# A change to a kernel

A Trainium2 kernel in raw Bass. Each change is traced through the code before it is run; then its result is given, and at the end why.

## The inputs

From the reference program:

~~~python
kernel_name = 'mk_conv_attn_hybrid_d2_conv_nhwc128_8b78d5'
~~~

The reference program's inputs, by name, type and shape:

~~~text
x: float32 [4, 32, 128, 128]
L0_conv_key_w: float32 [1, 16, 16, 9, 2]
L0_conv_key_skip_w: float32 [1, 16]
L0_conv_key_skip_b: float32 [16]
L0_conv_query_w: float32 [1, 16, 16, 9, 2]
L0_conv_query_skip_w: float32 [1, 16]
L0_conv_query_skip_b: float32 [16]
L0_conv_value_w: float32 [1, 16, 16, 9, 2]
L0_conv_value_skip_w: float32 [1, 16]
L0_conv_value_skip_b: float32 [16]
L0_conv_proj_w: float32 [16, 1, 32, 17, 2]
L0_conv_proj_skip_w: float32 [16, 1]
L0_conv_proj_skip_b: float32 [1]
L0_conv_norm1_g: float32 [1]
L0_conv_norm1_b: float32 [1]
L0_conv_attn_norm_g: float32 [1]
L0_conv_attn_norm_b: float32 [1]
L0_conv_norm2_g: float32 [1]
L0_conv_norm2_b: float32 [1]
L0_conv_mixer_w1: float32 [1, 1, 32, 17, 2]
L0_conv_mixer_skip_w1: float32 [1, 1]
L0_conv_mixer_skip_b1: float32 [1]
L0_conv_mixer_norm_g1: float32 [1]
L0_conv_mixer_norm_b1: float32 [1]
L0_conv_mixer_w2: float32 [1, 1, 32, 17, 2]
L0_conv_mixer_skip_w2: float32 [1, 1]
L0_conv_mixer_skip_b2: float32 [1]
L0_conv_mixer_norm_g2: float32 [1]
L0_conv_mixer_norm_b2: float32 [1]
L0_conv_mixer_out_g: float32 [1]
L0_conv_mixer_out_b: float32 [1]
L1_attn_rotation_params: float32 [16384]
L1_attn_entangle_params: float32 [16384]
L1_attn_Wq: float32 [128, 128]
L1_attn_Wk: float32 [128, 128]
L1_attn_Wv: float32 [128, 128]
L1_ffn_router_w: float32 [128, 8]
L1_ffn_router_b: float32 [8]
L1_ffn_expert_w: float32 [8, 128, 128]
L1_ffn_expert_b: float32 [8, 128]
~~~

## The kernel

This version passes the check below. Parts that the changes do not touch are left out, as marked.

~~~python
from contextlib import ExitStack
import numpy as np
import concourse.bass as bass
from concourse import mybir
F32 = mybir.dt.float32
F32R = mybir.dt.float32r
F16 = mybir.dt.float16
ALU = mybir.AluOpType
ACT = mybir.ActivationFunctionType
AX = mybir.AxisListType
P = 128
NB, NT, NH, NW = 4, 32, 128, 128
# ... lines 13 to 29 left out
SEQ = NT * NH
KT = SEQ // P
QC = 512
NQC = SEQ // QC
# ... lines 34 to 84 left out
        self.before, self.per = self.n, per
# ... lines 86 to 96 left out
def semaphores(nc, held, stage, names):
    made = {n: nc.alloc_semaphore(f"{stage}_{n}") for n in names.split()}
    held.extend(made.values())
    return Names(made)
def memory(nc, ctx, where):
# ... lines 102 to 117 left out
    with ExitStack() as l0:
# ... lines 119 to 148 left out
        m.half = sb(l0, "half_inverse", [P, 2, GRP * NW])
# ... lines 150 to 171 left out
    with ExitStack() as l1:
        m.kH = sb(l1, "keys_high", [P, SEQ], F32R)
        m.kL = sb(l1, "keys_low", [P, SEQ], F32R)
        m.v = sb(l1, "values", [P, KT, 2 * D + 2], F16)
# ... lines 176 to 186 left out
        m.rden = sb(l1, "reciprocals", [P, 8])
        m.sums = sb(l1, "softmax_sums", [P, 4])
# ... lines 189 to 205 left out
def stage_tokens(nc, held, m, ins, tok, const):
    s = semaphores(nc, held, "tokens", "tables x weights cleared scalars v sums averaged added rooted stored ready")
# ... lines 208 to 210 left out
    with nc.Block() as block:
# ... lines 212 to 225 left out
        def _(act):
# ... lines 227 to 250 left out
            act.wait_ge(s.added, 1)
            act.activation(m.spare[:, 320:352], m.spare[:, 320:352], ACT.Sqrt).then_inc(s.rooted, 1)
            act.wait_ge(s.added, 2)
# ... lines 254 to 258 left out
        def _(pe):
            pe.wait_ge(s.tables, 32)
            pe.wait_ge(s.sums, 1)
            pe.matmul(m.ps[0][:, 0:32], m.batch, m.spare[:, 192:224], start=True, stop=True).then_inc(s.averaged, 1)
            pe.wait_ge(s.sums, 2)
            pe.matmul(m.ps[1][:, 0:32], m.batch, m.spare[:, 352:384], start=True, stop=True).then_inc(s.averaged, 1)
        @block.vector
        def _(vec):
# ... lines 267 to 272 left out
            with vec.Fori(0, 32) as g:
                c.enter(g, 1)
                c.step(vec.bn_stats(gs[:, g, :], m.a[:, :, bass.ds(g * 4, 4)]))
            c.leave(32)
            vec.tensor_tensor(two, gs[:, :, 1], gs[:, :, 4], ALU.add).then_inc(s.sums, 1)
# ... lines 278 to 284 left out
            vec.scalar_tensor_tensor(out=var, in0=var, scalar=1.0 / 512, in1=work, op0=ALU.mult, op1=ALU.add)\
                .then_inc(s.sums, 1)
            vec.wait_ge(s.averaged, 2)
            vec.tensor_scalar(rstd, m.ps[1][:, 0:32], EPS, None, ALU.add).then_inc(s.added, 1)
            vec.wait_ge(s.rooted, 1)
            c.step(vec.reciprocal(rstd, rstd))
            with vec.Fori(0, 32) as g:
                c.enter(g, 1)
                c.step(vec.tensor_scalar(m.a[:, :, bass.ds(g * 4, 4)], m.a[:, :, bass.ds(g * 4, 4)],
                                         mean[:, bass.ds(g, 1)], rstd[:, bass.ds(g, 1)], ALU.subtract, ALU.mult))
            c.leave(32)
            vec.drain().then_inc(s.ready, 1)
            with vec.Fori(0, 32) as g:
                c.enter(g, 1)
                c.step(vec.bn_stats(gs[:, g, :], m.a[:, bass.ds(g * 4, 4), :].rearrange("p a b -> p (a b)")))
            c.leave(32)
            c.step(vec.bn_aggr(m.col[:, 2:4], m.spare[:, 0:192]))
            vec.tensor_scalar(m.col[:, 3:4], m.col[:, 3:4], EPS, None, ALU.add).then_inc(s.added, 1)
            vec.wait_ge(s.rooted, 2)
            vec.wait_ge(s.scalars, 16 * (len(SCALARS) + 7))
            c.step(vec.reciprocal(m.col[:, 4:5], m.col[:, 4:5]))
# ... lines 306 to 312 left out
def stage_forward(nc, held, m, tok):
    s = semaphores(nc, held, "forward", "in0 in1 in2 in3 first copied second scaled v")
# ... lines 315 to 318 left out
    with nc.Block() as block:
        @block.sync
        def _(sp):
            def body(it):
                for u in range(UN):
                    g = it * UN + u
                    reached(sp, s.first, g - UN + 1)
                    sp.dma_start(m.load[:, u], tok_img[:, bass.ds(g * GRP, GRP), :]).then_inc(arrived[u], 16)
# ... lines 327 to 330 left out
        def _(pe):
# ... lines 332 to 344 left out
            for r in range(rounds):
                reached(pe, s.scaled, r - 3)
# ... lines 347 to 351 left out
        def _(act):
            with act.Fori(0, NG // UN) as it:
                for u in range(UN):
                    g = it * UN + u
                    act.wait_ge(s.first, g + 1)
                    act.copy(m.half33[:, bass.ds(g * GRP, GRP), :],
                             m.ps[u % 2][:, 0:GRP * FQ].rearrange("p (t x) -> p t x", t=GRP)).then_inc(s.copied, 1)
        @block.vector
        def _(vec):
            c = Chain(vec, s.v)
            for r in range(rounds):
                vec.wait_ge(s.second, r + 1)
                vec.tensor_scalar(m.ft[:, r * per:r * per + per, :].rearrange("p x y -> p (x y)"),
                                  m.ps[4 + r % 4][:, 0:per * FQ], m.col[:, 0:1], None, ALU.mult)\
                    .then_inc(s.scaled, 1)
            vec.wait_ge(s.scaled, rounds)
# ... lines 368 to 375 left out
    c.step(vec.scalar_tensor_tensor(out=im[:, 0:K17], in0=sc, scalar=-1.0, in1=cs, op0=ALU.mult, op1=ALU.subtract))
def stage_modes(nc, held, m):
# ... lines 378 to 388 left out
    with nc.Block() as block:
        @block.vector
        def _(vec):
# ... lines 392 to 431 left out
            for b in range(NB):
                q = slice(NT * b, NT * b + NT)
# ... lines 434 to 526 left out
def stage_scores(nc, held, m):
# ... lines 528 to 531 left out
    with nc.Block() as block:
        def operands(k, j):
            a, part = left[j]
            return over(m.modesT[:, k, part, :], 1, HEADS), over(a[:, k, :], 2, P)
        @block.vector
        def _(vec):
# ... lines 538 to 553 left out
            c.step(vec.reciprocal(w.r1, w.r1))
            c.step(vec.tensor_tensor(m.prob, m.expo, over(w.r1, 2, NT), ALU.mult))
            vec.wait_ge(s.cleared, 2)
            for b in range(NB):
                q = slice(NT * b, NT * b + NT)
# ... lines 559 to 562 left out
            for b in range(NB):
                q = slice(NT * b, NT * b + NT)
# ... lines 565 to 583 left out
        def _(act):
            for k in range(LOWT):
                if k:
                    act.wait_ge(s.used, 4 * (k - 1) + 4)
                a, part = left[3]
                for h in range(HEADS):
                    ins = act.activation(m.prod[:, 3, h, :], m.modesT[:, k, part, :], ACT.Copy, scale=a[:, k, h:h + 1])
# ... lines 591 to 598 left out
        def _(pe):
            for k in range(LOWT):
                for j in range(4):
                    pe.wait_ge(ready[j], k + 1)
                    for b in range(NB):
                        q = slice(NT * b, NT * b + NT)
# ... lines 605 to 607 left out
            for b in range(NB):
                q = slice(NT * b, NT * b + NT)
# ... lines 610 to 621 left out
def stage_mix(nc, held, m, mix):
    s = semaphores(nc, held, "mix", "v mixed added stored xm used summed free reduced dc turned copied coef")
# ... lines 624 to 627 left out
    with nc.Block() as block:
        @block.tensor
        def _(pe):
            def body(it):
                for u in range(4):
                    i = it * 4 + u
                    reached(pe, s.added, i - 3)
                    pe.matmul(m.ps[u][:, :], m.mixA, a[:, bass.ds(i * 512, 512)], start=True, stop=True)\
# ... lines 636 to 639 left out
            for i, (k, q) in enumerate(steps):
                m0, n = MT[k]
                if i < 2:
                    pe.wait_ge(s.added, NCH)
                reached(pe, s.used, i - 2)
                for part in (0, 1):
                    mm = pe.matmul(m.ps[2 * (i % 3) + part][0:n, :], m.modes[:, part, m0:m0 + n],
                                   m.probT[:, 4 * q:4 * q + 4, :], start=True, stop=True)
                mm.then_inc(s.xm, 1)
            for k, (m0, n) in enumerate(MT):
# ... lines 650 to 654 left out
                for part in (0, 1):
                    mm = pe.transpose(m.ps[k % 3][:, part * P:part * P + n], m.modesT[0:n, k, part, :], m.ident[0:n, 0:n])
# ... lines 657 to 666 left out
        def _(sp):
            sp.wait_ge(s.added, NCH)
# ... lines 669 to 672 left out
        def _(vec):
            c = Chain(vec, s.v)
            with vec.Fori(0, NCH // 4) as it:
                for u in range(4):
                    i = it * 4 + u
                    vec.wait_ge(s.mixed, i + 1)
                    vec.tensor_scalar(a[:, bass.ds(i * 512, 512)], m.ps[u][:, :], m.col[:, 9:10], None, ALU.add)\
                        .then_inc(s.added, 1)
            for i, (k, q) in enumerate(steps):
# ... lines 682 to 684 left out
                for j, (part, u) in enumerate([(0, w.ur), (1, w.ui), (0, w.ui), (1, w.ur)]):
                    src = m.ps[2 * (i % 3) + part][0:n, :].rearrange("p (h t) -> p h t", h=4)
                    ins = vec.tensor_tensor(m.zprod[0:n, i % 2, j], src, over(u[0:n, k, 4 * q:4 * q + 4], 2, P), ALU.mult)
                ins.then_inc(s.used, 1)
                if q == 3:
                    vec.wait_ge(s.summed, i + 1)
                    for part in (0, 1):
                        ins = vec.tensor_reduce(m.modesT[0:n, k, part, :], m.zsum[0:n, part].rearrange("p h t -> p t h"),
# ... lines 693 to 717 left out
    return vec.scalar_tensor_tensor(out=g[:, 0, :, 1], in0=ip, scalar=-1.0, in1=im_, op0=ALU.mult, op1=ALU.subtract)
# ... lines 719 to 742 left out
def group(images, g):
    return images[:, bass.ds(g * GRP, GRP), :]
def banked(m, bank):
    return m.ps[bank][:, :].rearrange("p (t w) -> p t w", t=GRP)
def stage_inverse(nc, held, m, kind, mix=None, ins=None):
# ... lines 748 to 751 left out
    with nc.Block() as block:
        @block.sync
        def _(sp):
            if kind == 'proj':
                mix_img = mix.rearrange("t h w -> h t w")
                def load(t, u):
                    reached(sp, s.used, t - UN + 1)
                    sp.dma_start(group(m.b, t), mix_img[:, bass.ds(t * GRP, GRP), :]).then_inc(arrived[u], 16)
# ... lines 760 to 764 left out
        def _(pool):
            pool.memset(m.stage[:, :, GRP * FM:], 0.0)
            def step(t, u):
                if live(t):
                    reached(pool, s.cols, t - 1)
                    pool.tensor_copy(m.stage[0:FM, u % 2, 0:GRP * FM].rearrange("p (t x) -> p t x", t=GRP),
                                     m.coefT[:, :, bass.ds(t * GRP, GRP)].rearrange("p x t -> p t x"))\
# ... lines 772 to 778 left out
        def _(pe):
            def step(t, u):
# ... lines 781 to 788 left out
                if live(g):
                    pe.wait_ge(s.colsc, g + 1)
                    reached(pe, s.pre if kind == 'mix1' else s.used, g - 1)
                    pe.matmul(m.ps[2 + (u - 1) % 2][:, :], m.rows, m.half[0:FM, (u - 1) % 2, :], start=True, stop=True)\
# ... lines 793 to 803 left out
        def _(act):
            def step(t, u):
                if live(t):
                    act.wait_ge(s.cols, t + 1)
                    reached(act, s.rows, t - 1)
                    act.copy(m.half[0:FM, u % 2, :], m.ps[u % 2][0:FM, :]).then_inc(s.colsc, 1)
# ... lines 810 to 816 left out
                if kind == 'mix1' and live(g):
                    act.wait_ge(s.first, g + 1)
                    act.copy(m.half17[:, bass.ds(g * GRP, GRP), :],
# ... lines 820 to 823 left out
        def _(vec):
            def step(t, u, it):
                if kind == 'mix1' and live(t):
                    reached(vec, s.ready, t - 1)
                    for j in range(GRP):
                        img = t * GRP + j
                        e = vec.tensor_scalar(m.tmp[:, u % 2, j, :], m.b[:, bass.ds(img, 1), :],
                                              m.aff[:, 4, bass.ds(img, 1)], m.aff[:, 5, bass.ds(img, 1)],
# ... lines 832 to 849 left out
                if kind != 'mix1' and live(g):
                    if isinstance(g, int) and g == NG - 1:
                        vec.wait_ge(s.used, NG)
                    for j in range(GRP):
                        img = g * GRP + j
                        vec.bn_stats(m.stat[:, bass.ds(img, 1), :], dest[:, bass.ds(img, 1), :])
# ... lines 856 to 862 left out
def stage_factors(nc, held, m, kind):
    s = semaphores(nc, held, "factors_" + kind, "v ones sums summed added rooted")
    half = m.spare[:, 128:2176]
    ones, total, mean, var = m.spare[:, 0:P], half[:, 0:128], half[:, 128:256], half[:, 256:384]
    root, root2, t = half[:, 384:512], half[:, 512:640], half[:, 640:768]
    dev = half[:, 768:1024].rearrange("p (t k) -> p t k", k=2)
# ... lines 869 to 871 left out
    with nc.Block() as block:
        @block.tensor
        def _(pe):
            pe.wait_ge(s.ones, 1)
            for i, src in enumerate([total, t]):
                pe.wait_ge(s.sums, i + 1)
                pe.matmul(m.ps[i][:, 0:P], ones, src, start=True, stop=True).then_inc(s.summed, 1)
        @block.scalar
        def _(act):
            for i, (dst, src) in enumerate([(root, var), (root2, t)][:2 if kind == 'proj' else 1]):
                act.wait_ge(s.added, i + 1)
                act.activation(dst, src if i else root, ACT.Sqrt).then_inc(s.rooted, 1)
        @block.vector
        def _(vec):
            c = Chain(vec, s.v)
            vec.memset(ones, 1.0).then_inc(s.ones, 1)
            vec.tensor_tensor(total, m.stat[:, :, 1], m.stat[:, :, 4], ALU.add).then_inc(s.sums, 1)
# ... lines 889 to 894 left out
            vec.scalar_tensor_tensor(out=t, in0=t, scalar=float(NW // 2), in1=var, op0=ALU.mult, op1=ALU.add)\
                .then_inc(s.sums, 1)
            vec.wait_ge(s.summed, 2)
            c.step(vec.tensor_scalar(var, m.ps[1][:, 0:P], 1.0 / PIX, None, ALU.mult))
            vec.tensor_scalar(root, var, EPS, None, ALU.add).then_inc(s.added, 1)
            vec.wait_ge(s.rooted, 1)
            g, b = (2, 3) if kind == 'proj' else (14, 15)
            c.step(vec.reciprocal(root, root))
# ... lines 903 to 905 left out
            if kind == 'proj':
                c.step(vec.tensor_tensor(t, sc1, sc1, ALU.mult))
                c.step(vec.tensor_tensor(t, t, var, ALU.mult))
                vec.tensor_scalar(t, t, EPS, None, ALU.add).then_inc(s.added, 1)
                vec.wait_ge(s.rooted, 2)
                c.step(vec.reciprocal(root2, root2))
# ... lines 912 to 916 left out
def stage_attended(nc, held, m):
    s = semaphores(nc, held, "attended", "normed staged first copied")
    with nc.Block() as block:
        @block.vector
        def _(vec):
            def step(t, u):
                if live(t):
                    for j in range(GRP):
                        img = bass.ds(t * GRP + j, 1)
# ... lines 926 to 929 left out
                if live(g):
                    vec.wait_ge(s.first, g + 1)
                    vec.tensor_copy(m.half17[:, bass.ds(g * GRP, GRP), :],
# ... lines 933 to 936 left out
        def _(act):
            def step(t, u):
                act.wait_ge(s.normed, t + 1)
                reached(act, s.first, t - 1)
                for j in range(GRP):
                    img = bass.ds(t * GRP + j, 1)
# ... lines 943 to 956 left out
def stage_mixer(nc, held, m, i):
    s = semaphores(nc, held, f"mixer{i}", "v second added rooted coef turned copied")
# ... lines 959 to 964 left out
    with nc.Block() as block:
# ... lines 966 to 974 left out
        def _(act):
            act.wait_ge(s.added, 1)
# ... lines 977 to 979 left out
        def _(vec):
# ... lines 981 to 999 left out
            vec.tensor_scalar(var, var, EPS, None, ALU.add).then_inc(s.added, 1)
            vec.wait_ge(s.rooted, 1)
            c.step(vec.reciprocal(root, root))
# ... lines 1003 to 1006 left out
def stage_residual(nc, held, m, ins):
# ... lines 1008 to 1011 left out
    with nc.Block() as block:
        @block.sync
        def _(sp):
            def body(it):
                for u in range(UN):
                    g = it * UN + u
                    reached(sp, s.whole, g - UN + 1)
                    sp.dma_start(load[:, u], x_img[:, bass.ds(g * GRP, GRP), :]).then_inc(arrived[u], 16)
# ... lines 1020 to 1023 left out
        def _(act):
            def step(t, u):
                for j in range(GRP):
                    img = bass.ds(t * GRP + j, 1)
# ... lines 1028 to 1041 left out
        def _(vec):
            def step(t, u):
# ... lines 1044 to 1049 left out
                if live(g):
                    if isinstance(g, int) and g == NG - 1:
                        vec.wait_ge(s.whole, NG)
                    for j in range(GRP):
                        img = bass.ds(g * GRP + j, 1)
                        vec.bn_stats(m.stat[:, img, :], m.b[:, img, :])
            sweep(vec, step, 1)
def row_factors(vec, c, st, fac, factor, rooted):
# ... lines 1058 to 1064 left out
    c.step(vec.scalar_tensor_tensor(out=dev, in0=q, scalar=1.0 / D, in1=dev, op0=ALU.mult, op1=ALU.add))
    vec.tensor_scalar(dev, dev, EPS, None, ALU.add).then_inc(factor, 1)
    vec.wait_ge(rooted, 1)
    c.step(vec.reciprocal(dev, dev))
def stage_normed(nc, held, m, ins):
    s = semaphores(nc, held, "normed", "v loaded turned mapsc maps done rooted factor staged turnedr copied scaled units")
# ... lines 1071 to 1076 left out
    with nc.Block() as block:
# ... lines 1078 to 1085 left out
        def _(pe):
            pe.wait_ge(s.loaded, 80)
            pe.wait_ge(s.scaled, 1)
# ... lines 1089 to 1112 left out
        def _(vec):
# ... lines 1114 to 1123 left out
            c.step(vec.reciprocal(unit[:, 3:4], unit[:, 2:3]))
            vec.tensor_scalar(diag, m.ident, unit[:, 2:3], None, ALU.mult)
            vec.tensor_scalar(raw[:, 4, :], raw[:, 4, :], unit[:, 3:4], None, ALU.mult).then_inc(s.scaled, 1)
# ... lines 1127 to 1135 left out
            def step(t, u):
                reached(vec, s.turnedr, t - 1)
                for j in range(GRP):
                    img = t * GRP + j
                    e = vec.tensor_scalar(ln[:, u % 2, j, :], m.b[:, bass.ds(img, 1), :], fac[:, 0, bass.ds(img, 1)],
                                          fac[:, 1, bass.ds(img, 1)], ALU.subtract, ALU.mult)
# ... lines 1142 to 1144 left out
def stage_attention(nc, held, m):
    s = semaphores(nc, held, "attn", "proj_k proj_v k_high k_low k_squared k_norm k_norm_copied v_copied turned v_high "
                   "v_low proj_q q_high q_low q_squared q_norm q_norm_copied scores dist inner outer high low "
                   "summed_high summed_low left_a left_b sums merged scaled added")
    a = m.a[:, :, :].rearrange("p a b -> p (a b)")
    NC = SEQ // 512
    START = 2
    TILES = NQC * KT
    def results(c, slot):
        return a[:, bass.ds((c - slot) * QC, 2 * QC)].rearrange("p (j s d) -> p j s d", j=4, s=2)
    def both(j):
        return m.ps[4 + j][:, 0:2 * D + 2].rearrange("p (s d) -> p s d", s=2)[:, :, 0:D]
    with nc.Block() as block:
        @block.tensor
        def _(pe):
            for sem in (s.summed_high, s.summed_low):
                pe.sem_inc(sem, START)
            def project_queries(c):
                pe.wait_ge(s.q_norm_copied, START + c)
                pe.matmul(m.ps[3][:, :], m.maps[:, 0, :], a[:, bass.ds(c * QC, QC)], start=True, stop=True)\
                    .then_inc(s.proj_q, 1)
            def query_norms(c, slot):
                pe.wait_ge(s.q_squared, c + 1)
                pe.wait_ge(s.q_low, c + 1)
                pe.matmul(m.ps[3][:, :], m.halves[:, :], m.q2[:, slot, :], start=True, stop=True).then_inc(s.q_norm, 1)
            def norm_and_turn(b, ch):
                n = b * NC + ch
                pe.wait_ge(s.k_squared, n + 1)
                for j in range(4):
                    mm = pe.matmul(m.ps[6][:, ch * 4 + j:ch * 4 + j + 1], m.wt[:, ch % 2, j * P:j * P + P],
                                   m.halves[:, 0:1], start=True, stop=True)
                mm.then_inc(s.k_norm, 1)
                if ch >= 2:
                    pe.wait_ge(s.v_low, n - 1)
                pe.wait_ge(s.v_copied, n + 1)
                for j in range(4):
                    mm = pe.transpose(m.ps[7 if ch % 2 else 2][:, j * P:j * P + P], m.dist[:, ch % 2, j * P:j * P + P],
                                      m.ident)
                mm.then_inc(s.turned, 1)
            with pe.Fori(0, NB) as b:
                pe.wait_ge(s.dist, START + b * TILES)
                pe.wait_ge(s.left_a, START + b * (NQC * 2))
                pe.wait_ge(s.left_b, START + b * (NQC * 2))
                project_queries(b * NQC)
                for ch in range(NC):
                    n = b * NC + ch
                    src = a[:, bass.ds(n * 512, 512)]
                    if ch >= 2:
                        pe.wait_ge(s.k_low, n - 1)
                        pe.wait_ge(s.k_squared, n - 1)
                    pe.matmul(m.ps[ch % 2][:, :], m.maps[:, 1, :], src, start=True, stop=True).then_inc(s.proj_k, 1)
                    if ch >= 2:
                        pe.wait_ge(s.v_copied, n - 1)
                    pe.matmul(m.ps[4 + ch % 2][:, :], m.maps[:, 2, :], src, start=True, stop=True).then_inc(s.proj_v, 1)
                    if ch == 0:
                        query_norms(b * NQC, 0)
                    else:
                        norm_and_turn(b, ch - 1)
                norm_and_turn(b, NC - 1)
                for sem in (s.k_low, s.k_squared, s.v_low, s.v_copied):
                    pe.wait_ge(sem, (b + 1) * NC)
                pe.wait_ge(s.k_norm_copied, b + 1)
                def run(qc, slot, first, last):
                    c = b * NQC + qc
                    n0 = c * KT
                    def scores(k):
                        tile, q = k % KT, (slot + k // KT) % 2
                        if k == KT:
                            pe.wait_ge(s.q_low, c + 2)
                        if not first or k >= LEAD:
                            pe.wait_ge(s.dist, START + n0 + k + 1 - (2 if tile < 2 else 3))
                        for i, (key, query) in enumerate(((m.kH, m.qH), (m.kL, m.qH), (m.kH, m.qL))):
                            mm = pe.matmul(m.ps[tile % 3][:, :], key[:, tile * P:tile * P + P], query[:, q, :],
                                           start=(i == 0), stop=(i == 2))
                        mm.then_inc(s.scores, 1)
                    def sum_low(k):
                        pe.wait_ge(s.low, START + n0 + k + 1)
                        for j in range(4):
                            mm = pe.matmul(m.ps[4 + j][:, 0:D + 1], m.wL[:, k % 2, j * P:j * P + P],
                                           m.v[:, k, 0:D + 1], start=False, stop=(k == KT - 1))
                        mm.then_inc(s.summed_low, 1)
                    if first:
                        for k in range(LEAD):
                            scores(k)
# ... lines 1229 to 1237 stand in the diff
                            if k == 0 and not first:
                                pe.wait_ge(s.left_a if j < 2 else s.left_b, START + (c - 1) * 2 + j % 2 + 1)
                            mm = pe.matmul(m.ps[4 + j][:, 0:2 * D + 1], m.wH[:, k % 2, j * P:j * P + P],
                                           m.v[:, k, 0:2 * D + 1], start=(k == 0), stop=False)
                        mm.then_inc(s.summed_high, 1)
                        if k > 0:
                            sum_low(k - 1)
                    sum_low(KT - 1)
                run(0, 0, True, False)
                with pe.Fori(0, NQC // 2 - 1) as pair:
                    for i in (1, 2):
                        run(pair * 2 + i, i % 2, False, False)
                run(NQC - 1, 1, False, True)
        @block.vector
# ... lines 1252 to 1264 stand in the diff
                    if ch < NC:
                        vec.wait_ge(s.proj_k, n + 1)
                        vec.tensor_copy(m.kH[:, part], m.ps[ch % 2][:, :]).then_inc(s.k_high, 1)
                    if ch < NC:
                        vec.wait_ge(s.k_high, n + 1)
                        vec.tensor_tensor(m.kL[:, part], m.ps[ch % 2][:, :], m.kH[:, part], ALU.subtract)\
                            .then_inc(s.k_low, 1)
                    if ch > 0:
                        tiles = slice(4 * ch - 4, 4 * ch)
                        vec.wait_ge(s.v_high, n)
                        vec.tensor_tensor(m.v[:, tiles, D + 1:2 * D + 1],
                                          m.ps[2 if ch % 2 else 7][:, :].rearrange("p (j d) -> p j d", j=4),
                                          m.v[:, tiles, 0:D], ALU.subtract).then_inc(s.v_low, 1)
                vec.wait_ge(s.k_norm, (b + 1) * NC)
                vec.tensor_copy(m.k2[:, :], m.ps[6][:, 0:KT]).then_inc(s.k_norm_copied, 1)
                vec.wait_ge(s.k_norm_copied, b + 1)
                def distances(qc, slot, k):
                    c = b * NQC + qc + k // KT
                    t, slot = (b * NQC + qc) * KT + k, (slot + k // KT) % 2
                    if k % KT == 0:
                        vec.wait_ge(s.q_norm_copied, START + c + 1)
                    vec.wait_ge(s.scores, t + 1)
                    vec.wait_ge(s.outer, START + t - 1)
                    vec.scalar_tensor_tensor(out=m.dist[:, k % 2, :], in0=m.ps[k % KT % 3][:, :],
                                             scalar=m.k2[:, k % KT:k % KT + 1], in1=m.q2[:, slot, :],
                                             op0=ALU.subtract, op1=ALU.subtract).then_inc(s.dist, 1)
                def high_part(qc, k):
                    t = (b * NQC + qc) * KT + k
                    vec.wait_ge(s.outer, START + t + 1)
                    vec.wait_ge(s.summed_high, START + t - 1)
                    vec.wait_ge(s.low, START + t - 1)
                    vec.tensor_copy(m.wH[:, k % 2, :], m.wt[:, k % 2, :]).then_inc(s.high, 1)
                def leave_banks(qc, slot):
# ... lines 1298 to 1332 stand in the diff
                            distances(qc, slot, k + 1)
                        high_part(qc, k)
# ... lines 1335 to 1356 stand in the diff
                act.sem_inc(sem, START)
            def square_queries(c, slot):
                act.wait_ge(s.proj_q, c + 1)
                act.wait_ge(s.q_low, c + 1)
                act.activation(m.q2[:, slot, :], m.ps[3][:, :], ACT.Square).then_inc(s.q_squared, 1)
            def copy_norms(c, slot):
                act.wait_ge(s.q_norm, c + 1)
                act.copy(m.q2[:, slot, :], m.ps[3][:, :]).then_inc(s.q_norm_copied, 1)
            with act.Fori(0, NB) as b:
                act.wait_ge(s.low, START + b * TILES)
                act.wait_ge(s.summed_high, START + b * TILES)
                act.wait_ge(s.summed_low, START + b * TILES)
                square_queries(b * NQC, 0)
                for ch in range(NC + 1):
                    n = b * NC + ch
                    if ch < NC:
                        act.wait_ge(s.proj_v, n + 1)
                        if ch >= 2:
                            act.wait_ge(s.turned, n - 1)
                        act.copy(m.dist[:, ch % 2, :], m.ps[4 + ch % 2][:, :]).then_inc(s.v_copied, 1)
                    if ch == 0:
                        copy_norms(b * NQC, 0)
                    if ch < NC:
                        act.wait_ge(s.k_low, n + 1)
                        if ch >= 2:
                            act.wait_ge(s.k_norm, n - 1)
                        act.activation(m.wt[:, ch % 2, :], m.ps[ch % 2][:, :], ACT.Square).then_inc(s.k_squared, 1)
                    if ch > 0:
                        act.wait_ge(s.turned, n)
                        act.copy(m.v[:, 4 * ch - 4:4 * ch, 0:D],
                                 m.ps[2 if ch % 2 else 7][:, :].rearrange("p (j d) -> p j d", j=4)).then_inc(s.v_high, 1)
                act.wait_ge(s.k_norm, (b + 1) * NC)
                def leave_banks(qc, slot):
# ... lines 1390 to 1396 stand in the diff
                def run(qc, slot, first, last):
                    n0 = (b * NQC + qc) * KT
                    for k in range(KT):
                        act.wait_ge(s.dist, START + n0 + k + 1)
                        act.activation(m.dist[:, k % 2, :], m.dist[:, k % 2, :], ACT.Exp, scale=2.0).then_inc(s.inner, 1)
                        act.wait_ge(s.low, START + n0 + k - 1)
                        act.wait_ge(s.inner, n0 + k + 1)
# ... lines 1404 to 1412 stand in the diff
                    for i in (1, 2):
                        run(pair * 2 + i, i % 2, False, False)
                run(NQC - 1, 1, False, True)
                leave_banks(NQC - 1, 1)
        @block.gpsimd
        def _(pool):
            pool.sem_inc(s.low, START)
            with pool.Fori(0, NB * NQC) as c:
                for k in range(KT):
                    pool.wait_ge(s.high, START + c * KT + k + 1)
                    pool.wait_ge(s.summed_low, START + c * KT + k - 1)
                    pool.tensor_tensor(m.wL[:, k % 2, :], m.wt[:, k % 2, :], m.wH[:, k % 2, :], ALU.subtract)\
                        .then_inc(s.low, 1)
def stage_experts(nc, held, m, ins, out):
    s = semaphores(nc, held, "experts", "loaded v factor rooted normed turned copied logits shifted exp gates gates_turned "
                   "gates_copied biased tiles scaled_a scaled_b scaled_sum reduced partly result stored0 stored1")
    out_img = out.rearrange("b t h w -> h (b t) w")
    ONE = 1
    stored = [s.stored0, s.stored1]
    with nc.Block() as block:
        @block.sync
        def _(sp):
            with nc.allow_non_contiguous_dma(reason="weights of the experts, once"):
                sp.dma_start(m.w8[:, :].rearrange("p (e c) -> p e c", e=EXPERTS),
                             ins['L1_ffn_expert_w'].rearrange("e d c -> d e c")).then_inc(s.loaded, 16)
                sp.dma_start(m.rw[:, :], ins['L1_ffn_router_w']).then_inc(s.loaded, 16)
                sp.dma_start(m.rb[:, :], ins['L1_ffn_router_b'].partition_broadcast(P)).then_inc(s.loaded, 16)
                sp.dma_start(m.eb[:, :], ins['L1_ffn_expert_b']).then_inc(s.loaded, 16)
            with sp.Fori(0, NG // 2) as it:
                for u in (0, 1):
                    g = it * 2 + u
                    sp.wait_ge(s.result, g + 1)
                    sp.dma_start(out_img[:, bass.ds(g * GRP, GRP), :], m.y[:, u]).then_inc(stored[u], 16)
            for u in (0, 1):
                sp.wait_ge(stored[u], NG // 2 * 16)
        @block.tensor
        def _(pe):
            pe.wait_ge(s.loaded, 64)
            def experts(g, u, tiles):
                for j in tiles:
                    n = g * GRP + j
                    reached(pe, s.scaled_a, n - 1)
                    reached(pe, s.scaled_b, n - 1)
                    for h in (0, 1):
                        mm = pe.matmul(m.ps[4 + 2 * (j % 2) + h][:, :], m.lnT[:, u, j, :], m.w8[:, 512 * h:512 * h + 512],
                                       start=True, stop=True)
                    mm.then_inc(s.tiles, 1)
            def step(t, u):
                if live(t):
                    pe.wait_ge(s.normed, t + 1)
                    reached(pe, s.copied, t)
                    for j in range(GRP):
                        mm = pe.transpose(m.ps[0][:, j * P:j * P + P], m.ln[:, u % 2, j, :], m.ident)
                    mm.then_inc(s.turned, 1)
                g, v = t - 1, (u - 1) % 2
                if live(g):
                    pe.wait_ge(s.gates_copied, g + 1)
                    reached(pe, s.result, g)
                    for j in range(GRP):
                        mm = pe.matmul(m.ps[3][:, j * D:j * D + D], m.gT[:, v, j, :], m.eb[:, :], start=True, stop=True)
                    mm.then_inc(s.biased, 1)
                    experts(g, v, (0, 1))
                if live(t):
                    pe.wait_ge(s.copied, t + 1)
                    reached(pe, s.shifted, t)
                    for j in range(GRP):
                        mm = pe.matmul(m.ps[1][:, j * EXPERTS:j * EXPERTS + EXPERTS], m.lnT[:, u % 2, j, :], m.rw[:, :],
                                       start=True, stop=True)
                    mm.then_inc(s.logits, 1)
                if live(g):
                    experts(g, v, (2, 3))
                if live(t):
                    pe.wait_ge(s.gates, t + 1)
                    reached(pe, s.gates_copied, t)
                    for j in range(GRP):
                        mm = pe.transpose(m.ps[2][0:EXPERTS, j * P:j * P + P], m.gt[:, u % 2, 5, j, :], m.ident)
                    mm.then_inc(s.gates_turned, 1)
            sweep(pe, step, 1)
        @block.scalar
        def _(act):
# ... lines 1493 to 1531 left out
        def _(vec):
# ... lines 1533 to 1536 left out
            def normed(t, u):
                reached(vec, s.turned, t - 1)
                for j in range(GRP):
                    img = bass.ds(t * GRP + j, 1)
# ... lines 1541 to 1558 left out
            def gates(t, u):
# ... lines 1560 to 1576 left out
                c.step(vec.reciprocal(total, total))
# ... lines 1578 to 1644 left out
def kernel(**inputs):
# ... lines 1646 to 1659 left out
    return got.results[0]["result"]
~~~

## The check

Each version is built for the chip and then run in the instruction-level simulator with its race detector on. The run must end, and the outputs must be finite and agree with the reference within bounds. A version can fail by a data race, a semaphore race, a deadlock, NaN or inf, wrong values, a read of memory that it has not written, or a refusal by the build. The simulator fills memory that was never written with NaN and refuses most reads of bytes that still belong to an earlier tile. The race detector takes semaphore waits and drains, with what follows from them, as order. Queue order serves between TensorE's matmuls and transposes, except in the row-tile case below; on another engine it does not order a compute instruction's write after an earlier compute instruction's read, whatever the distance. It also counts as data races, when nothing orders them, two engines on one PSUM bank and 32-partition quadrant, reads included; two matmuls from different row tiles of one tiling mode into one bank and quadrant; and two Pool instructions in which different Q7 cores both read or both write the same 16 partitions, the cores being counted from each operand's start partition. A wait on an engine's compute instruction covers its earlier compute instructions. Most reads of SBUF or PSUM bytes last written under another tensor's name are refused, padding included.

## Change 1, to the kernel above

~~~diff
--- before.py
+++ after.py
@@ -1229,9 +1229,9 @@
                     for k in range(KT):
                         if k + LEAD < (KT if last else KT + LEAD):
                             scores(k + LEAD)
-                        if k == 8 and not last:
+                        if k == 12 and not last:
                             project_queries(c + 1)
-                        if k == 17 and not last:
+                        if k == 22 and not last:
                             query_norms(c + 1, 1 - slot)
                         pe.wait_ge(s.high, START + n0 + k + 1)
                         for j in range(4):
@@ -1252,13 +1252,15 @@
         def _(vec):
             for sem in (s.q_norm_copied, s.dist, s.high, s.left_a, s.added):
                 vec.sem_inc(sem, START)
-            def split_queries(c, slot):
+            def high_queries(c, slot):
                 vec.wait_ge(s.proj_q, c + 1)
                 vec.tensor_copy(m.qH[:, slot, :], m.ps[3][:, :]).then_inc(s.q_high, 1)
+            def low_queries(c, slot):
                 vec.wait_ge(s.q_high, c + 1)
                 vec.tensor_tensor(m.qL[:, slot, :], m.ps[3][:, :], m.qH[:, slot, :], ALU.subtract).then_inc(s.q_low, 1)
             with vec.Fori(0, NB) as b:
-                split_queries(b * NQC, 0)
+                high_queries(b * NQC, 0)
+                low_queries(b * NQC, 0)
                 for ch in range(NC + 1):
                     n = b * NC + ch
                     part = slice(ch * 512, ch * 512 + 512)
@@ -1298,35 +1300,40 @@
                     c = b * NQC + qc
                     vec.wait_ge(s.summed_high, START + (c + 1) * KT)
                     vec.wait_ge(s.summed_low, START + (c + 1) * KT)
-                    vec.wait_ge(s.added, START + c)
+                    vec.wait_ge(s.added, START + c * 2)
                     for j in (0, 1):
                         vec.tensor_copy(m.sums[:, j:j + 1], m.ps[4 + j][:, D:D + 1])
                         vec.tensor_copy(results(c, slot)[:, j], both(j)).then_inc(s.left_a, 1)
-                def merge(qc, slot):
+                def merge(qc, slot, half):
                     c = b * NQC + qc
                     vec.wait_ge(s.left_a, START + (c + 1) * 2)
                     vec.wait_ge(s.left_b, START + (c + 1) * 2)
-                    vec.reciprocal(m.rden[:, 0:4], m.sums[:, :])
+                    part = slice(2 * half, 2 * half + 2)
+                    vec.reciprocal(m.rden[:, part], m.sums[:, part])
                     r = results(c, slot)
-                    vec.tensor_tensor(r[:, :, 0], r[:, :, 0], r[:, :, 1], ALU.add).then_inc(s.merged, 1)
-                def finish(qc, slot):
+                    vec.tensor_tensor(r[:, part, 0], r[:, part, 0], r[:, part, 1], ALU.add).then_inc(s.merged, 1)
+                def divide(qc, slot, half):
                     c = b * NQC + qc
                     r = results(c, slot)
-                    vec.wait_ge(s.merged, c + 1)
-                    for j in range(4):
+                    vec.wait_ge(s.merged, c * 2 + half + 1)
+                    for j in (2 * half, 2 * half + 1):
                         e = vec.scalar_tensor_tensor(out=r[:, j, 0], in0=r[:, j, 0], scalar=m.rden[:, j:j + 1],
                                                      in1=m.unit[:, :], op0=ALU.mult, op1=ALU.mult)
                     e.then_inc(s.scaled, 1)
-                    vec.wait_ge(s.scaled, c + 1)
-                    x = m.b[:, bass.ds(c * 4, 4), :]
-                    vec.tensor_tensor(x, r[:, :, 0], x, ALU.add).then_inc(s.added, 1)
-                def statistics(qc, slot):
+                def add(qc, slot, half):
                     c = b * NQC + qc
-                    vec.wait_ge(s.added, START + c + 1)
+                    vec.wait_ge(s.scaled, c * 2 + half + 1)
+                    x = m.b[:, bass.ds(c * 4 + 2 * half, 2), :]
+                    vec.tensor_tensor(x, results(c, slot)[:, 2 * half:2 * half + 2, 0], x, ALU.add).then_inc(s.added, 1)
+                def statistics(qc, slot, half):
+                    c = b * NQC + qc
+                    vec.wait_ge(s.added, START + c * 2 + half + 1)
                     vec.tensor_copy(m.rden[:, 4:8], m.rden[:, 0:4])
-                    for j in range(4):
+                    for j in (2 * half, 2 * half + 1):
                         row = bass.ds(c * 4 + j, 1)
                         vec.bn_stats(m.st[:, row, :], m.b[:, row, :])
+                LATER = {2: (merge, 0), 3: (merge, 1), 5: (divide, 0), 6: (divide, 1), 8: (add, 0), 10: (add, 1),
+                         12: (statistics, 0), 14: (statistics, 1)}
                 def run(qc, slot, first, last):
                     for k in range(KT):
                         if k + 1 < KT or not last:
@@ -1335,22 +1342,22 @@
                         if not first:
                             if k == 0:
                                 leave_banks(qc - 1, 1 - slot)
-                            if k == 2:
-                                merge(qc - 1, 1 - slot)
-                            if k == 4:
-                                finish(qc - 1, 1 - slot)
-                            if k == 7:
-                                statistics(qc - 1, 1 - slot)
-                        if k == 12 and not last:
-                            split_queries(b * NQC + qc + 1, 1 - slot)
+                            if k in LATER:
+                                part, half = LATER[k]
+                                part(qc - 1, 1 - slot, half)
+                        if k == 16 and not last:
+                            high_queries(b * NQC + qc + 1, 1 - slot)
+                        if k == 18 and not last:
+                            low_queries(b * NQC + qc + 1, 1 - slot)
                 distances(0, 0, 0)
                 run(0, 0, True, False)
                 with vec.Fori(0, NQC // 2 - 1) as pair:
                     for i in (1, 2):
                         run(pair * 2 + i, i % 2, False, False)
                 run(NQC - 1, 1, False, True)
-                for part in (leave_banks, merge, finish, statistics):
-                    part(NQC - 1, 1)
+                leave_banks(NQC - 1, 1)
+                for part, half in LATER.values():
+                    part(NQC - 1, 1, half)
         @block.scalar
         def _(act):
             for sem in (s.outer, s.left_b):
@@ -1390,7 +1397,7 @@
                     c = b * NQC + qc
                     act.wait_ge(s.summed_high, START + (c + 1) * KT)
                     act.wait_ge(s.summed_low, START + (c + 1) * KT)
-                    act.wait_ge(s.added, START + c)
+                    act.wait_ge(s.added, START + c * 2)
                     for j in (2, 3):
                         act.copy(m.sums[:, j:j + 1], m.ps[4 + j][:, D:D + 1])
                         act.copy(results(c, slot)[:, j], both(j)).then_inc(s.left_b, 1)
@@ -1404,9 +1411,9 @@
                         act.activation(m.wt[:, k % 2, :], m.dist[:, k % 2, :], ACT.Exp).then_inc(s.outer, 1)
                         if k == 0 and not first:
                             leave_banks(qc - 1, 1 - slot)
-                        if k == 12 and not last:
+                        if k == 20 and not last:
                             square_queries(b * NQC + qc + 1, 1 - slot)
-                        if k == 20 and not last:
+                        if k == 25 and not last:
                             copy_norms(b * NQC + qc + 1, 1 - slot)
                 run(0, 0, True, False)
                 with act.Fori(0, NQC // 2 - 1) as pair:
~~~

### Trace

1. Hunks in order.
 - PE run: `project_queries(c + 1)` moves from k=8 to 12 and `query_norms` from 17 to 22 (bank 3; `proj_q`, `q_norm`).
 - Vector: `split_queries` becomes `high_queries` and `low_queries` (`m.qH`, `m.qL`, `q_high`, `q_low`).
 - Vector `leave_banks`: the `added` wait becomes `START + c * 2`.
 - `merge`, `divide`, `add` and `statistics` work on halves (`m.rden`, `m.sums`, results in `m.a`, `m.b`, `m.st`; `merged`, `scaled`, `added` now rise twice a chunk).
 - Vector run: a `LATER` table places the halves at k=2,3,5,6,8,10,12,14; the high split is at 16 and the low at 18. The batch tail runs all `LATER` parts back to back.
 - Act: `added` wait `START + c * 2`; square at k=20, norm copy at 25.

2. Constants: SEQ=4096, KT=32, NQC=8, START=2. LEAD is not printed.

3. Question: can the moved query work deadlock? PE at k=12 waits `q_norm_copied` ≥ 2+c+1, reached by the copy made for chunk c. Vector at k=16 waits `proj_q` ≥ c+2, supplied at PE k=12. Vector then makes `q_low` at k=18. Act's square comes after its outer Exp of k=20, and needs dist 20 and `q_low` c+2. Vector k=18 needs only outer 18 from act, which precedes the square. PE k=22 waits `q_squared`; act reaches it with scores 20, issued at PE k=20-LEAD. Act k=25 needs `q_norm` from PE k=22, and vector's `high_part(21)` needs outer 21, which act issues after the square. No cycle appears for a small LEAD such as 2 or 3.

4. The consumers at the end of the chunk: `if k == KT: pe.wait_ge(s.q_low, c + 2)` falls at PE k=32-LEAD, after vector k=18. `distances` at vector k=31 waits `q_norm_copied` START+c+2, supplied at act k=25. With `last`, none of this is issued.

5. Bank 3: PE projection, vector high read (after `proj_q`), vector low read (after `q_high`), act square (after `q_low`), PE norms (after `q_squared` and `q_low`), act copy (after `q_norm`). Each pair of engines has a wait. Scores stay in banks 0 to 2 and sums in 4 to 7, so no collision arises.

6. Buffers of the split: `qH[1-slot]` was last read by scores of chunk c-1. The `proj_q` wait covers earlier PE instructions, including those matmuls. `q2[1-slot]` was last read by distances of chunk c-1; act has waited on dist 20 of chunk c. Closed.

7. Counts. `added` starts at 2 and chunk 0 raises it to 4. `leave_banks` for c=0 waits 2; for c=1 it waits 4, meaning both adds of chunk 0. For c=31 it waits 64, which is 62 adds plus 2. Act uses the same number, and vector adds for c-1 happen at k=8 and 10 of chunk c, before the leave of chunk c. `merged` for c=0 goes to 1 and 2; `divide` waits 1 and 2. `scaled` likewise. `statistics` waits 3 and 4.

8. Shapes: `r[:, part, 0]` is [128,2,128]; `x` is `m.b` rows c*4+2*half, two rows, [128,2,128]; the `m.sums` and `m.rden` slices are [128,2]. These match. The local name `part` in `merge` is a slice and in `run` a function; each is its own local.

9. Results region: c=0 and c=1 both use a[0:1024]. `leave_banks` for c=1 waits `added` 4, after `add(…,0)` and `add(…,1)` of chunk 0 have read it. The projection of chunk 1 read a[512:1024] at k=12 of chunk 0, before the leave for chunk 0, and vector has waited on `proj_q`. Closed by those waits and, for act's write of a[512:1024], by act's own `proj_q` wait in its square.

10. `m.sums` and `m.rden[0:4]` reuse: the next writes of `m.sums` follow `added`, which follows `scaled` and then `merged`, and the merged increment covers the reciprocal. The reciprocals of chunk c+1 overwrite `m.rden[0:4]`, read by the statistics copies at k=12 and 14 of the previous trip. A later dist of vector is awaited by act and act's `outer` is awaited by vector, so the reads are ordered before that write.

11. New access: `vec.tensor_copy(m.rden[:, 4:8], m.rden[:, 0:4])` now runs twice per chunk, both writing the same four columns. Inside the run, the first is at k=12 and the second at k=14. Vector issues dist 14 at k=13, after the first copy; act waits for it and raises outer 14; `high_part(14)` waits for outer 14 before the second copy. That orders the two writes.

12. The same pair in the tail: `for part, half in LATER.values()` issues merge 0, merge 1, divide 0, divide 1, add 0, add 1, statistics 0, statistics 1. Statistics 0 waits `added` ≥ START+2c+1, copies into `m.rden[:, 4:8]`, then does two `bn_stats`. Statistics 1 waits `added` ≥ START+2c+2. That increment comes from add 1, issued before the first copy, so the wait does not cover the first copy. Neither the copy nor the `bn_stats` increments anything, and no drain stands between. Both copies write the same 16 bytes per partition.

13. Does queue order close this? The Trainium skill's VectorE page says a later operation normally starts after the pipe empties, yet warns that this is a start-to-start gap and not a visibility fence. Semaphore waits and drains count as order, with queue order granted to TensorE only. The explicit statement for other engines is about a write after an earlier read; a write after a write two instructions later is not named. On the strict reading the two copies are unordered conflicting writes. The old tail had a single `statistics` call and hence a single copy.

14. Other tail accesses: divide waits on its own merge, add on its own divide, and statistics 0 reads rows completed by add 0. The `rden[0:4]` read in statistics 0 follows the merged wait in divide 1. The values are right in any order, since both copies carry the same data.

15. Weighing: counts, banks, liveness and shapes hold. The one place without an ordering line is the pair of copies into `m.rden[:, 4:8]` in the batch tail, met at the end of the first batch. The forecast is a data race; the remaining doubt is whether the detector lets two spaced writes of one Vector queue stand.

Verdict before the run: it fails with a data race (chance of passing: 36 in 100).

### Result

The version failed with a data race.

~~~text
RaceCondition: Single-core race (core 0)
WRITE(reciprocals) without proper synchronization with prior op WRITE(reciprocals) which is DVE instruction #2095, but this WRITE is only synchronized with DVE instructions through #2094.
Prior Instruction I-10487 : DVE TensorCopy wait:S[attn_added]>=R[DVE_tmp_10484] out=[dt.float32@reciprocals_set+4:[[8, 128], [1, 4]]] in=[dt.float32@reciprocals_set:[[8, 128], [1, 4]]] 
Current Instruction I-10513 : DVE TensorCopy wait:S[attn_added]>=R[DVE_tmp_10510] out=[dt.float32@reciprocals_set+4:[[8, 128], [1, 4]]] in=[dt.float32@reciprocals_set:[[8, 128], [1, 4]]] 
~~~

## Trying a fix

Step 12 found it: the prior write, DVE #2095 (I-10487), is statistics 0's copy into `m.rden[:, 4:8]`. I-10513, statistics 1's copy, is covered only through #2094, add 1. Each half needs its own two columns, as `merge` already does for `m.rden[:, part]`.

~~~diff
--- before.py
+++ after.py
@@ -1329,5 +1329,5 @@
                     c = b * NQC + qc
                     vec.wait_ge(s.added, START + c * 2 + half + 1)
-                    vec.tensor_copy(m.rden[:, 4:8], m.rden[:, 0:4])
+                    vec.tensor_copy(m.rden[:, 4 + 2 * half:6 + 2 * half], m.rden[:, 2 * half:2 * half + 2])
                     for j in (2 * half, 2 * half + 1):
                         row = bass.ds(c * 4 + j, 1)
~~~

Half 0 writes columns 4 and 5, half 1 columns 6 and 7, so the tail copies share no byte. Each reads only its own half's reciprocals, covered by the `merged` wait in `divide`. The same columns return a chunk later, after `dist`, `outer` and the bank waits. No count or size changes. The two tail reciprocals, also on neighbouring columns, raised no complaint. The remaining risk is a hidden fault in a later batch, which looks small. Chance of passing: 90 in 100.

The patched version passed the check.

The run confirms that two columns per half remove the reported conflict, and it raised no further fault; the patched version was not run on a chip. The patch cures the fault: no wait was added, and it gives up neither an overlap nor a part of the change. Each copy now moves two columns where it moved four, so "No count or size changes" holds only for the semaphore counts and for `m.rden` itself. Columns 4:8 still end with the same four reciprocals. The printed code shows no other place to mend.

## Why change 1 failed

Under the check's terms, only waits and drains order two writes of the same bytes on the Vector queue. Before the change, `statistics` made one copy a chunk, and the waits between chunks ordered the next one. On a chip (not run) the overlap was expected to do no harm: both copies carry the same reciprocals, since both merges precede them, and no printed line reads columns 4:8.

The trace in hindsight. Steps 11 and 12 decided it: they separated the ordered pair in the run from the unordered pair in the tail, and named the add as the source of the awaited increment. Step 13 is false in "a write after a write two instructions later": two `bn_stats` lie between, so the second copy is the third instruction after the first. The result settles the doubt of step 15: two spaced writes of the same bytes on one Vector queue do not stand without a wait or a drain that orders them. LEAD is left out, so step 3 rested on the guess "for a small LEAD such as 2 or 3"; the patched version keeps the same schedule and its run ended.

To carry over. When one call is split into halves that write the same scratch columns, check the second write against the first at every call site, including a tail that runs the parts back to back. A semaphore wait on a compute instruction's increment covers that engine's compute instructions only up to the one whose increment reaches the awaited count.
